# A change to a kernel

A Trainium2 kernel in raw Bass. Each change is traced through the code before it is run; then its result is given, and at the end why.

## The inputs

The reference program's inputs, by name, type and shape:

~~~text
x: float32 [4096, 128]
adj: float32 [4096, 4096]
L0_gnn_W_in: float32 [128, 128]
L0_gnn_W_out: float32 [128, 128]
L2_gnn_weight: float32 [256, 128]
L3_gnn_W: float32 [128, 128]
L3_gnn_b: float32 [128]
~~~

## The kernel

This version passes the check below. Parts that the changes do not touch are left out, as marked.

~~~python
from contextlib import ExitStack
import concourse.bass as bass
from concourse import mybir
P = 128
BANK = 512
F32 = mybir.dt.float32
F32R = mybir.dt.float32r
ALU = mybir.AluOpType
ACT = mybir.ActivationFunctionType
AX = mybir.AxisListType
FLT_MAX = 3.4028234663852886e38
EPS = 1e-5
def gnn_stack_kernel(nc, x_in, adj, w_in, w_out, w_l2, w_l3, b_l3, out):
    N, D = x_in.shape
    assert D == P and N == 4096
    T = N // P
    WIDE = 1024
    SL = N // WIDE
    TS = WIDE // P
    GT = BANK // P
    NG = T // GT
    SUP = N // BANK
    SLOTS = SUP * 4
    LAG = 2
    NRAW = 5
    RING0 = 4
    KEEP = 2
    PAIRS = (T - KEEP) // 2
# ... lines 29 to 31 left out
    adjT = nc.dram_tensor("adjT_scratch", [SL, T, P, WIDE], F32, kind="Internal").ap()
    adjT_v = adjT.rearrange("s t p c -> p s t c")
    ctx = ExitStack()
    with ctx:
        def sb(name, shape, dt=F32):
            return ctx.enter_context(nc.sbuf_tensor(name, shape, dt))
        def sem(name):
            return ctx.enter_context(nc.semaphore(name))
# ... lines 40 to 45 left out
        KEEP_AT = nc.sbuf_base
# ... lines 47 to 61 left out
        rs_part = sb("rs_part", [P, SL, T])
        cs_part = sb("cs_part", [P, SL, TS * SUP])
        rs = sb("rs", [P, T])
        rs_pos = sb("rs_pos", [P, T])
        rs_den = sb("rs_den", [P, T])
        rs_inv = sb("rs_inv", [P, T])
        cs = sb("cs", [P, T])
        cs_pos = sb("cs_pos", [P, TS])
        cs_is0 = sb("cs_is0", [P, TS])
        cs_den = sb("cs_den", [P, TS])
        cs_inv = sb("cs_inv", [P, TS])
        rs_is0 = sb("rs_is0", [P, T])
        c1_raw = sb("c1_raw", [P, T])
# ... lines 75 to 84 left out
        psP = ctx.enter_context(nc.psum_tensor("psP", [P, 2, BANK], F32))
        psT = ctx.enter_context(nc.psum_tensor("psT", [P, 2, BANK], F32))
        psQ = ctx.enter_context(nc.psum_tensor("psQ", [P, 2, BANK], F32))
        psE = ctx.enter_context(nc.psum_tensor("psE", [P, 2, BANK], F32))
# ... lines 89 to 113 left out
        rs_den_ok = sem("rs_den_ok")
        rs_inv_ok = sem("rs_inv_ok")
        c1_step = sem("c1_step")
        a_hi = sem("a_hi")
        a_lo = sem("a_lo")
        a_used = sem("a_used")
        p_half = sem("p_half")
        p_out = sem("p_out")
        e_done = sem("e_done")
        e_used = sem("e_used")
        ln_stats = sem("ln_stats")
        ln_mv = sem("ln_mv")
        ln_eps = sem("ln_eps")
        ln_rstd = sem("ln_rstd")
        ln_shift = sem("ln_shift")
        ln_minus = sem("ln_minus")
        half_ok = sem("half_ok")
        hn_ok = sem("hn_ok")
        pool_late = sem("pool_late")
        hs_hi = sem("hs_hi")
        hs_lo = sem("hs_lo")
        ht_done = sem("ht_done")
        ht_out = sem("ht_out")
        g_done = sem("g_done")
        g_out = sem("g_out")
        g_used = sem("g_used")
        part_out = sem("part_out")
        y_ok = sem("y_ok")
        o_ok = sem("o_ok")
        o_out = sem("o_out")
        def f32(ap):
            return ap.bitcast(F32)
        def cols(t, first, n):
            return t[:, bass.ds(first, n)]
        def base(p):
            return T * SL * (p - 1)
        RAW_PASS0 = [16 * SL * SUP // 2 if s < RING0 else 0 for s in range(NRAW)]
        RAW_CHUNK = PAIRS // NRAW * 16
        PLACES1 = [k % 5 if k < 20 else k % 4 for k in range(T)]
        def place2(n):
            return n % 5
        def turn1(k):
            return next(d for d in range(1, T + 1) if PLACES1[(k - d) % T] == PLACES1[k])
        def turn2(n):
            return 5 if n >= 5 else turn1(n)
        def hi_at(place):
            return hi[:, place, :] if place < 4 else hj_hi[:, :]
        def lo_at(place):
            return lo[:, place, :] if place < 4 else hj_lo[:, :]
        def slot(m):
            return (m + RING0) % NRAW
        def raw_count(kk):
            return RAW_PASS0[slot(kk)] + (kk // NRAW + 1) * 16
        def tile1(oc, k):
            if k < KEEP:
                return keep[:, k, bass.ds(oc * WIDE, WIDE)]
            return raw[:, slot((k - KEEP) // 2), k % 2, :]
        def nat_tile(r, first=0, n=WIDE):
            return raw[:, (r // 2) % RING0, r % 2, first:first + n]
        def nat_landed(J, r):
            return raw_in[(r // 2) % RING0], J * (SUP // 2 * 16) + (r // (2 * RING0) + 1) * 16
        def t_dst(q):
            return stage[:, q % 4, :, :]
        def hn_view(g):
            return acc[:, g * BANK:(g + 1) * BANK]
        def hi_on_act(q, last):
            return q % 4 != 0 if last else q % 2 == 1
        ACT_HI = SLOTS // 2
        LN0, LN1, LN2, LN3 = 0, NG, 2 * NG, 3 * NG
        E0 = 2 * SL + NG
        VISITS = [
            (2, 0, (0, 1, 2, 3), ()), (2, 1, (1, 2, 3, 0), (0,)),
            (2, 2, (2, 3, 0, 1), (0, 1)), (2, 3, (3, 0, 1, 2), (0, 1, 2)),
            (3, 2, (2, 3), ()), (3, 3, (3,), ()), (3, 1, (1, 2, 3), (2, 3)), (3, 0, (0, 2, 3, 1), (1, 2, 3)),
            (4, 3, (3, 2, 1, 0), ()), (4, 2, (3, 2, 1, 0), ()), (4, 1, (1, 0), ()), (4, 0, (0,), ())]
        TILES = [(v, J * TS + j) for v, visit in enumerate(VISITS) for J in visit[2] for j in range(TS)]
        END = [sum(TS * len(visit[2]) for visit in VISITS[:v + 1]) for v in range(len(VISITS))]
        LAST2 = 3
        HOP2 = 8
        TAIL = 19
        EARLY_BLOCKS = VISITS[HOP2 - 1][2][:3]
        EARLY = 1 + len(EARLY_BLOCKS)
        EARLY_PAIR = END[HOP2] // 2 - EARLY
        BOTH = [v for v, visit in enumerate(VISITS) if visit[3]]
        PARTS = [v for v, (p, c, Js, both) in enumerate(VISITS) if len(Js) < SL]
        AFTER0 = dict(rows=(4, 5), add=(7, 10), stats=(9, 12), aggregate=(11, 14), norm=(15, 18), split=(17, 20))
        AFTER1 = dict(rows=(4, 5), add=(7, 9), stats=(11, 13), aggregate=(14, 16), norm=(18, 20), turn=(21, 23),
                      turn_out=(23, 25), w_top=(25, 27), w_top_out=(28, 30))
        LAST1 = dict(AFTER1, stats=(10, 13), aggregate=(12, 15), norm=(16, 19), split=(18, 21))
        STEPS2 = dict(copy=(2, 2), part=(4, 4), rows=(4, 5), add=(6, 8), stats=(10, 12), aggregate=(13, 15),
                      norm=(17, 19), split=(18, 20))
        STEPS3 = dict(copy=(2, 2), part=(4, 4), rows=(4, 5), add=(6, 7),
                      split=(12, 14), silu=(8, 10), out=(12, 14), store=(16, 18))
        SOONER = dict(STEPS2, rows=(1, 2), add=(3, 4), stats=(4, 6), aggregate=(5, 8), norm=(8, 11),
                      split=(9, 12))
        def due(n, step, i):
            for v in range(len(VISITS)):
                steps = STEPS2 if v < LAST2 else SOONER if v == LAST2 else STEPS3
                if step in steps and n == END[v] + steps[step][i]:
                    return v
            return None
        def split_count(p, k):
            if p == 2:
                return NG * 2 + k // GT + 1
            made = [c for q, c, Js, both in VISITS if q == p - 1].index(k // TS)
            return NG * p + 2 * made + k % TS // GT + 1
        def is_early(m):
            return EARLY_PAIR <= m < EARLY_PAIR + EARLY
        def ring_pair(m):
            return m if m < EARLY_PAIR else m - EARLY
        def pair_landed(m):
            if is_early(m):
                return early_in, 16 * (m - EARLY_PAIR + 1)
            return raw_in[slot(ring_pair(m))], SL * RAW_CHUNK + raw_count(ring_pair(m))
        def pair_place(m):
            if is_early(m):
                if m == EARLY_PAIR:
                    return acc[:, 2 * WIDE:4 * WIDE].rearrange("p (t c) -> p t c", c=WIDE)
                J = EARLY_BLOCKS[m - EARLY_PAIR - 1]
                return keep[:, :, J * WIDE:(J + 1) * WIDE]
            return raw[:, slot(ring_pair(m)), :, :]
        def tile2(n):
            return pair_place(n // 2)[:, n % 2, :]
        def product_of(v):
            return psP if v % 2 == 0 else psT
        def chunks_done(v):
            return 2 * SL + v + 1
        def e_index(v, i):
            return E0 + 2 * (SL + v) + i
        def y_view(i):
            return stage[:, 2 + i, 0, :]
        def z_view(i):
            return stage[:, i, 1, :]
        def norm_view(i):
            return stage[:, i, 0, :]
        block = ctx.enter_context(nc.Block())
        @block.sync
        def _(sp):
            def load_super(J, I, guard):
                for half in range(2):
                    s = (2 * I + half) % RING0
                    if guard and half == 0:
                        sp.wait_ge(nat_used, J * SLOTS + I * 4 - 4)
                    sp.dma_start(raw[:, s, :, :],
                                 adj_t[:, 4 * I + 2 * half:4 * I + 2 * half + 2, bass.ds(J * WIDE, WIDE)]
                                 ).then_inc(raw_in[s], 16)
            def store_half(J, I, h):
                sp.wait_ge(t_out, (J * SLOTS + 4 * I + 2 * h + 2) * 2)
                src = stage[:, 2 * h:2 * h + 2, :, :].rearrange("p u b c -> p (u b) c")
                sp.dma_start(adjT_v[:, I // 2, bass.ds(J * TS + 4 * h, 4), (I % 2) * BANK:(I % 2 + 1) * BANK],
                             src).then_inc(stored[h], 16)
            def load_pair(oc, kk):
                sp.dma_start(raw[:, slot(kk), :, :], adj_t[:, KEEP + 2 * kk:KEEP + 2 * kk + 2, bass.ds(oc * WIDE, WIDE)]
                             ).then_inc(raw_in[slot(kk)], 16)
            def slab(J, first=False, last=False):
                for I in range(SUP):
                    if I + 1 < SUP:
                        load_super(J, I + 1, guard=not (first and I == 0))
                    elif not last:
                        load_super(J + 1, 0, guard=True)
                    if last and 1 <= I <= SL:
                        sp.dma_start(keep[:, :, (I - 1) * WIDE:I * WIDE],
                                     adj_t[:, 0:KEEP, (I - 1) * WIDE:I * WIDE]).then_inc(keep_in, 16)
                    if last and I == SUP - 2:
                        load_pair(0, 0)
                    if last and I == SUP - 1:
                        sp.wait_ge(nat_used, SL * SLOTS - 4)
                        load_pair(0, 1)
                        load_pair(0, 2)
                    store_half(J, I, 0)
                    store_half(J, I, 1)
            sp.dma_start(x[:, 0:BANK].rearrange("p (t d) -> p t d", d=P), x_t[:, 0:GT, :]).then_inc(x_loaded[0], 16)
            sp.dma_start(x[:, BANK:WIDE].rearrange("p (t d) -> p t d", d=P), x_t[:, GT:TS, :]).then_inc(x_loaded[1], 16)
            load_super(0, 0, guard=False)
            sp.dma_start(x[:, WIDE:2 * WIDE].rearrange("p (t d) -> p t d", d=P), x_t[:, TS:2 * TS, :]).then_inc(x_loaded[2], 16)
            sp.dma_start(x[:, 2 * WIDE:].rearrange("p (t d) -> p t d", d=P), x_t[:, 2 * TS:, :]).then_inc(x_loaded[3], 16)
            for w, src in ((wi, w_in), (wo, w_out), (w2a, w_l2[0:P, :]), (w2b, w_l2[P:2 * P, :]), (w3, w_l3)):
                sp.dma_start(w[:, :], src).then_inc(w_in_sem, 16)
            sp.dma_start(b3[:, :], b_l3.partition_broadcast(P)).then_inc(w_in_sem, 16)
            slab(0, first=True)
            for J in range(1, SL - 1):
                slab(J)
            slab(SL - 1, last=True)
            def load_chunk(oc, lead):
                for kk in range(PAIRS):
                    if lead and kk < 3:
                        continue
                    if lead and kk < NRAW:
                        if kk == 3:
                            sp.wait_ge(nat_used, SL * SLOTS)
                    elif kk >= NRAW:
                        sp.wait_ge(a_lo, oc * T + KEEP + 2 * (kk - NRAW) + 2)
                    else:
                        sp.wait_ge(a_lo, oc * T - T + KEEP + 2 * (kk + PAIRS - NRAW) + 2)
                    load_pair(oc, kk)
            load_chunk(0, True)
            for oc in range(1, SL):
                load_chunk(oc, False)
            for h in range(2):
                sp.wait_ge(stored[h], 16 * SL * SUP)
            def load_visit_pair(m):
                v, k = TILES[2 * m]
                place = pair_place(m)
                sp.dma_start(place, adjT_v[:, VISITS[v][1], k:k + 2, :]).then_inc(pair_landed(m)[0], 16)
            for m in range(len(TILES) // 2):
                if is_early(m):
                    continue
# ... lines 321 to 325 left out
                for e in range(EARLY):
                    if freed - END[HOP2 - 2] == TS * e + 4:
                        if e == 0:
                            sp.wait_ge(p_out, 2 * chunks_done(HOP2 - 3))
                        else:
                            sp.wait_ge(a_used, base(2) + END[HOP2 - 2] + TS * e)
                        load_visit_pair(EARLY_PAIR + e)
                sp.wait_ge(a_lo, base(2) + freed)
                load_visit_pair(m)
        @block.gpsimd
        def _(pool):
# ... lines 337 to 341 left out
            pool.wait_ge(half_ok, 1)
            def norm_factors(i, index):
                pool.wait_ge(ln_mv, index + 1)
                pool.tensor_scalar(var_eps[:, i, :], meanvar[:, i, :, 1], EPS, None, op0=ALU.add).then_inc(ln_eps, 1)
                pool.wait_ge(ln_eps, index + 1)
                pool.tensor_tensor(rstd[:, i, :], var_eps[:, i, :], minus_half[:, :], ALU.pow).then_inc(ln_rstd, 1)
            def norm_shift(i, index):
                pool.wait_ge(ln_mv, index + 1)
                pool.tensor_scalar(var_eps[:, i, :], meanvar[:, i, :, 1], EPS, None, op0=ALU.add).then_inc(ln_eps, 1)
                pool.tensor_scalar(minus_mean[:, i, :], meanvar[:, i, :, 0], -1.0, None, op0=ALU.mult).then_inc(ln_minus, 1)
                pool.wait_ge(ln_eps, index + 1)
                pool.tensor_tensor(rstd[:, i, :], var_eps[:, i, :], minus_half[:, :], ALU.pow).then_inc(ln_rstd, 1)
                pool.wait_ge(ln_minus, index + 1 - LN1)
                pool.wait_ge(ln_rstd, index + 1)
                pool.tensor_tensor(shift[:, i, :], minus_mean[:, i, :], rstd[:, i, :], ALU.mult).then_inc(ln_shift, 1)
            def slab(J):
                pool.wait_ge(cs_sum, J + 1)
                pool.tensor_scalar(cs_pos[:, :], cols(cs, J * TS, TS), 0.0, None, op0=ALU.max).then_inc(cs_step, 1)
                pool.tensor_scalar(cs_is0[:, :], cols(cs, J * TS, TS), 0.0, None, op0=ALU.is_le).then_inc(cs_step, 1)
                pool.wait_ge(cs_step, 2 * (J + 1))
                if J > 0:
                    pool.wait_ge(cs_inv_ok, J)
                pool.tensor_tensor(cs_den[:, :], cs_pos[:, :], cs_is0[:, :], ALU.add).then_inc(cs_den_ok, 1)
# ... lines 365 to 368 left out
            for I in range(SUP):
                if I >= 2:
                    G = I - 2
                    norm_shift(G % 2, LN1 + G)
                r = slice(GT * I, GT * I + GT)
                pool.wait_ge(rs_sum, I + 1)
                pool.tensor_scalar(rs_pos[:, r], rs[:, r], 0.0, None, op0=ALU.max).then_inc(rs_step, 1)
                pool.tensor_scalar(rs_is0[:, r], rs[:, r], 0.0, None, op0=ALU.is_le).then_inc(rs_step, 1)
                pool.wait_ge(rs_step, 2 * I + 2)
                pool.tensor_tensor(rs_den[:, r], rs_pos[:, r], rs_is0[:, r], ALU.add).then_inc(rs_den_ok, 1)
# ... lines 379 to 394 left out
        def _(act):
            def split_h(g, src, index, func):
                act.wait_ge(hn_ok, index + 1)
                act.activation(h_hi[:, g * BANK:(g + 1) * BANK], src, func).then_inc(hs_hi, 1)
            def split_group(p, g):
                split_h(g, hn_view(g), NG * p + g, ACT.Copy)
            def norm_relu(i, index, first_col, dst):
                act.wait_ge(ln_shift, index + 1 - NG)
                for t in range(GT):
                    ins = act.activation(dst[:, t * P:(t + 1) * P], x[:, first_col + t * P:first_col + (t + 1) * P],
                                         ACT.Relu, scale=rstd[:, i, t:t + 1], bias=shift[:, i, t:t + 1])
                ins.then_inc(hn_ok, 1)
            def norm_group(p, g):
                norm_relu(g % 2, NG * p + g, g * BANK, hn_view(g))
            def natural_hi(J, q, first):
                g = J * SLOTS + q
                if q % 2 == 0:
                    act.wait_ge(*nat_landed(J, q))
                if not (first and q < 2):
                    act.wait_ge(nat_used, g - 1)
                act.activation(hi[:, q % 2, :], nat_tile(q), ACT.Copy,
                               accum_out=rs_part[:, bass.ds(J, 1), q:q + 1].rearrange("p a b -> p (a b)")).then_inc(nat_hi, 1)
            def slab(J, first=False, last=False):
# ... lines 418 to 420 left out
                if not first:
                    for b in range(2):
                        if b == 0:
                            act.wait_ge(p_half, J)
                        else:
                            act.wait_ge(nat_used, J * SLOTS)
                        act.activation(pt[:, b * BANK:(b + 1) * BANK], psP[:, b, :], ACT.Copy).then_inc(p_out, 1)
                for q in range(SLOTS):
                    g = J * SLOTS + q
# ... lines 430 to 435 left out
                    for b in range(2):
                        act.wait_ge(t_done, 2 * g + b + 1)
                        act.activation(t_dst(q)[:, b, :], psT[:, b, :], ACT.Copy,
                                       accum_out=cs_part[:, bass.ds(J, 1), (2 * u + b) * SUP + q // 4:(2 * u + b) * SUP + q // 4 + 1]
                                       .rearrange("p a b -> p (a b)")).then_inc(t_out, 1)
# ... lines 441 to 458 left out
            def copy_product(src, count, ready):
                for b in range(2):
                    if b == 0:
                        act.wait_ge(p_half, count)
                    else:
                        act.wait_ge(*ready)
                    act.activation(pt[:, b * BANK:(b + 1) * BANK], src[:, b, :], ACT.Copy).then_inc(p_out, 1)
            def lead_splits(p, k):
                if p == 2 and k == 3:
# ... lines 468 to 478 left out
            def transposed_norms(c, k):
                for i in range(2):
                    if c < SL and k == AFTER1["norm"][i]:
                        norm_group(2, 2 * (c - 1) + i)
                    if k == AFTER1["turn_out"][i]:
                        act.wait_ge(ht_done, 2 * (c - 1) + i + 1)
                        act.activation(norm_view(i), psT[:, i, :], ACT.Copy).then_inc(ht_out, 1)
                    if k == AFTER1["w_top_out"][i]:
                        act.wait_ge(g_done, 2 * (c - 1) + i + 1)
                        act.activation(z_view(i), psQ[:, i, :], ACT.Copy).then_inc(g_out, 1)
            def chunk(oc, lead=False, last=False):
                for k in range(T):
# ... lines 491 to 501 left out
                    elif not (lead and k == 4):
                        act.wait_ge(a_used, n - turn1(k) + 1)
                    act.activation(hi_at(PLACES1[k]), tile1(oc, k), ACT.Copy).then_inc(a_hi, 1)
                    if k == 1:
                        if lead:
                            copy_product(psP, SL, (nat_used, SL * SLOTS))
                        else:
                            copy_product(psP, SL + oc, (a_used, oc * T))
                    if lead:
                        lead_splits(1, k)
# ... lines 512 to 521 left out
            chunk(SL - 1, last=True)
            for n in range(len(TILES) + TAIL):
                if n < len(TILES):
                    if n % 2 == 0:
                        act.wait_ge(*pair_landed(n // 2))
                    act.wait_ge(a_used, base(2) + n - turn2(n) + 1)
                    act.activation(hi_at(place2(n)), tile2(n), ACT.Copy).then_inc(a_hi, 1)
                if n < T:
                    if n == 1:
                        copy_product(psP, 2 * SL, (a_used, base(2)))
                    lead_splits(2, n)
                    transposed_norms(SL, n)
                v = due(n, "copy", 0)
                if v is not None:
                    if v not in PARTS:
                        copy_product(product_of(v), chunks_done(v), (a_used, base(2) + END[v]))
                v = due(n, "part", 0)
                if v is not None:
                    if v in BOTH:
                        c = VISITS[v][1]
                        if v in PARTS:
                            act.wait_ge(p_out, 2 * chunks_done(v))
                        if v == BOTH[0]:
                            act.wait_ge(hs_lo, 3 * NG)
                        act.wait_ge(a_used, base(2) + END[v])
                        for b in range(2):
                            act.activation(acc[:, c * WIDE + b * BANK:c * WIDE + (b + 1) * BANK], psQ[:, b, :],
                                           ACT.Copy).then_inc(part_out, 1)
                for i in range(2):
                    v = due(n, "silu", i)
                    if v is not None:
                        act.wait_ge(e_used, e_index(v, i) + 1)
                        act.activation(y_view(i), z_view(i), ACT.Silu).then_inc(y_ok, 1)
                    v = due(n, "norm", i)
                    if v is not None:
                        norm_relu(i, LN3 + 2 * v + i, VISITS[v][1] * WIDE + i * BANK, norm_view(i))
                    v = due(n, "split", i)
                    if v is not None and v < HOP2:
                        g = 2 * VISITS[v][1] + i
                        gs = slice(g * BANK, (g + 1) * BANK)
                        if v <= LAST2:
# ... lines 563 to 567 left out
                    v = due(n, "store", i)
                    if v is not None and v >= HOP2:
                        g = 2 * VISITS[v][1] + i
                        act.wait_ge(o_ok, 2 * (v - HOP2) + i + 1)
                        act.dma_start(out_t[:, g * GT:(g + 1) * GT, :],
# ... lines 573 to 575 left out
        def _(dve):
            def ln_a(i, rows):
                for t in range(GT):
                    ins = dve.bn_stats(stats[:, i, t, :], rows(t))
                ins.then_inc(ln_stats, 1)
            def ln_b(i):
                for t in range(GT):
                    ins = dve.bn_aggr(meanvar[:, i, t, :], stats[:, i, t, :])
                ins.then_inc(ln_mv, 1)
            def ln_d(i, index, rows, dst):
                dve.wait_ge(ln_rstd, index + 1)
                for t in range(GT):
                    ins = dve.tensor_scalar(dst(t), rows(t), meanvar[:, i, t, 0:1], rstd[:, i, t:t + 1],
                                            op0=ALU.subtract, op1=ALU.mult)
                ins.then_inc(hn_ok, 1)
            def split_h(g, src, index, relu):
                dve.wait_ge(hs_hi, index + 1)
                gs = slice(g * BANK, (g + 1) * BANK)
                if relu:
                    dve.scalar_tensor_tensor(h_lo[:, gs], src, 0.0, f32(h_hi[:, gs]), op0=ALU.max, op1=ALU.subtract).then_inc(hs_lo, 1)
                else:
                    dve.tensor_tensor(h_lo[:, gs], src, f32(h_hi[:, gs]), ALU.subtract).then_inc(hs_lo, 1)
            def split_group(p, g):
                split_h(g, hn_view(g), NG * p + g, False)
            def x_rows(first_col):
                return lambda t: cols(x, first_col + t * P, P) if not isinstance(first_col, int) \
                    else x[:, first_col + t * P:first_col + (t + 1) * P]
            def scaled_add(e, bank, first_col, inv):
                dve.wait_ge(e_done, e + 1)
                xr = x_rows(first_col)
                for t in range(GT):
                    ins = dve.scalar_tensor_tensor(xr(t), psE[:, bank, t * P:(t + 1) * P], inv(t), xr(t),
                                                   op0=ALU.mult, op1=ALU.add)
                ins.then_inc(e_used, 1)
            def first_rows(g):
                return x_rows(g * BANK)
            def first_hn(g):
                return lambda t: pt[:, (g % 2) * BANK + t * P:(g % 2) * BANK + (t + 1) * P]
            def first_step(g, step):
                i = g % 2
                if step == 0:
                    dve.wait_ge(x_loaded[min(g, 2) if g < 4 else 3], 16)
                    ln_a(i, first_rows(g))
                if step == 1:
                    dve.wait_ge(ln_stats, g + 1)
                    ln_b(i)
                if step == 3:
                    if g >= 2:
                        dve.wait_ge(hs_lo, g - 1)
                    ln_d(i, g, first_rows(g), first_hn(g))
            def natural_lo(J, q):
                g = J * SLOTS + q
                dve.wait_ge(nat_hi, g + 1)
                dve.tensor_tensor(lo[:, q % 2, :], nat_tile(q), f32(hi[:, q % 2, :]), ALU.subtract).then_inc(nat_lo, 1)
            def add_q(J, I, first):
                dve.wait_ge(t_used, J * SLOTS + 4 * I + 4)
                a = acc[:, I * BANK:(I + 1) * BANK]
                if first and I < SUP - 1:
                    dve.tensor_copy(a, psQ[:, I % 2, :]).then_inc(q_added, 1)
                else:
                    if I == SUP - 1:
                        dve.wait_ge(acc_zero, 1)
                    dve.wait_ge(q_added, J * SUP + I + 1 - SUP if I < SUP - 1 else J * SUP + I)
                    dve.tensor_tensor(a, psQ[:, I % 2, :], a, ALU.add).then_inc(q_added, 1)
            def slab(J, first=False, last=False):
                natural_lo(J, 0)
                if first:
                    split_h(1, pt[:, BANK:2 * BANK], LN0 + 1, True)
                for q in range(SLOTS):
# ... lines 645 to 665 left out
                    if not first:
# ... lines 667 to 670 left out
                        if q in (4, 5):
# ... lines 672 to 674 left out
                            scaled_add(2 * (J - 1) + i, i, J * WIDE - WIDE + i * BANK,
                                       lambda t, i=i: cs_inv[:, i * GT + t:i * GT + t + 1])
                    n_act = J * ACT_HI + sum(hi_on_act(r, last) for r in range(q + 1))
                    n_dve = J * (SLOTS - ACT_HI) + sum(not hi_on_act(r, last) for r in range(q + 1))
                    if by_act:
                        dve.wait_ge(t_hi_act, n_act)
# ... lines 681 to 697 left out
                part = cs_part[:, bass.ds(J, 1), :].rearrange("p a (t s) -> p (a t) s", s=SUP)
                dve.reduce_sum(cols(cs, J * TS, TS), part, axis=AX.X).then_inc(cs_sum, 1)
            def row_factors(G):
                dve.wait_ge(rs_den_ok, G + 1)
                r = slice(G * GT, (G + 1) * GT)
                dve.reciprocal(rs_inv[:, r], rs_den[:, r]).then_inc(rs_inv_ok, 1)
            def row_update(G):
                dve.wait_ge(rs_inv_ok, G + 1)
                scaled_add(2 * (SL - 1) + G, G % 2, G * BANK,
                           lambda t: rs_inv[:, G * GT + t:G * GT + t + 1])
            def ln_group(G, step):
                if step == 0:
                    dve.wait_ge(e_used, 2 * (SL - 1) + G + 1)
                    ln_a(G % 2, x_rows(G * BANK))
                if step == 1:
                    dve.wait_ge(ln_stats, LN1 + G + 1)
                    dve.wait_ge(hn_ok, LN1 + G - 1)
                    ln_b(G % 2)
# ... lines 716 to 723 left out
            def last_of_pass0(k):
# ... lines 725 to 745 left out
                if k == 22:
                    dve.wait_ge(c1_step, 1)
                    dve.tensor_scalar(c1_safe[:, :], c1_raw[:, :], FLT_MAX, -FLT_MAX, op0=ALU.min, op1=ALU.max).then_inc(c1_step, 1)
                if k == 24:
                    dve.wait_ge(c1_step, 2)
                    dve.tensor_tensor(c1_ok[:, :], c1_safe[:, :], c1_raw[:, :], ALU.is_equal).then_inc(c1_step, 1)
            def last_chunk(c, k, plan):
                for i in range(2):
                    col = (c - 1) * WIDE + i * BANK
                    if k == plan["add"][i]:
                        if i == 0:
                            dve.wait_ge(pool_late, 1)
                        scaled_add(E0 + 2 * (c - 1) + i, i, col, lambda t: cols(c1, (c - 1) * TS + i * GT + t, 1))
                    if k == plan["stats"][i]:
                        ln_a(i, x_rows(col))
                    if k == plan["aggregate"][i]:
                        ln_b(i)
            def norm_waits(e, ln, k, plan):
                for i in range(2):
                    if k == plan["stats"][i]:
                        dve.wait_ge(e_used, e + i + 1)
                    if k == plan["aggregate"][i]:
                        dve.wait_ge(ln_stats, ln + i + 1)
            def lead_splits(p, k):
                if p == 2 and k == 3:
                    split_group(p, NG - 4)
                if k == 5:
                    split_group(p, NG - 3)
                for i in range(2):
                    if k == (AFTER0 if p == 1 else LAST1)["split"][i]:
                        split_group(p, NG - 2 + i)
# ... lines 777 to 795 left out
            chunk(SL - 1, last=True)
            for n in range(len(TILES) + TAIL):
                if n < T:
                    norm_waits(E0 + 2 * (SL - 1), LN2 + 2 * (SL - 1), n, LAST1)
                for i in range(2):
                    v = due(n, "stats", i)
                    if v is not None:
                        dve.wait_ge(e_used, e_index(v, i) + 1)
                    v = due(n, "aggregate", i)
                    if v is not None:
                        dve.wait_ge(ln_stats, LN3 + 2 * v + i + 1)
                if n < len(TILES):
                    dve.wait_ge(a_hi, base(2) + n + 1)
                    dve.tensor_tensor(lo_at(place2(n)), tile2(n), f32(hi_at(place2(n))),
                                      ALU.subtract).then_inc(a_lo, 1)
                if n < T:
                    lead_splits(2, n)
                    last_chunk(SL, n, LAST1)
                v = due(n, "copy", 0)
                if v is not None and v in PARTS:
                    c = VISITS[v][1]
                    dve.wait_ge(part_out, 2 * (BOTH.index(max(w for w in BOTH if VISITS[w][1] == c and w < v)) + 1))
                    for b in range(2):
                        if b == 0:
                            dve.wait_ge(p_half, chunks_done(v))
                        else:
                            dve.wait_ge(a_used, base(2) + END[v])
                        bs = slice(b * BANK, (b + 1) * BANK)
                        dve.tensor_tensor(pt[:, bs], product_of(v)[:, b, :], acc[:, c * WIDE + b * BANK:c * WIDE + (b + 1) * BANK],
                                          ALU.add).then_inc(p_out, 1)
                for i in range(2):
                    v = due(n, "add", i)
                    if v is not None:
                        col = VISITS[v][1] * WIDE + i * BANK
                        dve.wait_ge(e_done, e_index(v, i) + 1)
                        if v <= LAST2:
# ... lines 832 to 837 left out
                    v = due(n, "stats", i)
                    if v is not None:
                        ln_a(i, x_rows(VISITS[v][1] * WIDE + i * BANK))
                    v = due(n, "aggregate", i)
                    if v is not None:
                        ln_b(i)
                    v = due(n, "split", i)
                    if v is not None and v < HOP2:
                        dve.wait_ge(hs_hi, 3 * NG + 2 * v + i + 1)
                        g = 2 * VISITS[v][1] + i
                        gs = slice(g * BANK, (g + 1) * BANK)
                        if v <= LAST2:
# ... lines 850 to 852 left out
                    v = due(n, "out", i)
                    if v is not None and v >= HOP2:
                        g = 2 * VISITS[v][1] + i
                        gs = slice(g * BANK, (g + 1) * BANK)
                        dve.wait_ge(y_ok, 2 * (v - LAST2 - 1) + i + 1)
                        dve.tensor_tensor(x[:, gs], y_view(i), x[:, gs], ALU.add).then_inc(o_ok, 1)
        @block.tensor
        def _(pe):
            def product(dst, w_hi, w_lo, m_hi, m_lo, first, last):
                pe.matmul(dst, w_hi, m_hi, start=first, stop=False)
                pe.matmul(dst, w_hi, m_lo, start=False, stop=False)
                return pe.matmul(dst, w_lo, m_hi, start=False, stop=last)
            half = [slice(b * BANK, (b + 1) * BANK) for b in range(2)]
            def tile_product(k, r, first, last, copied, dst=psP, w_hi=h_hi, w_lo=h_lo):
                wh, wl = w_hi[:, k * P:(k + 1) * P], w_lo[:, k * P:(k + 1) * P]
                r_hi, r_lo = hi_at(r), lo_at(r)
                if first or last:
                    for b in range(2):
                        if first and copied is not None:
                            pe.wait_ge(p_out, 2 * copied - 1 + b)
                        end = product(dst[:, b, :], wh, wl, r_hi[:, half[b]], r_lo[:, half[b]], first, last)
                        if last and b == 0:
                            end.then_inc(p_half, 1)
                    return end
                return both_banks(dst, r, wh, wl, False, False)
            def both_banks(dst, r, wh, wl, first, last):
                for m, opens in ((hi_at(r), first), (lo_at(r), False)):
                    for b in range(2):
                        pe.matmul(dst[:, b, :], wh, m[:, half[b]], start=opens, stop=False)
                for b in range(2):
                    end = pe.matmul(dst[:, b, :], wl, hi_at(r)[:, half[b]], start=False, stop=last)
                return end
            def rows(i, t):
                return pt[:, i * BANK + t * P:i * BANK + (t + 1) * P]
            def row_product(bank, src, w):
                for t in range(GT):
                    end = pe.matmul(psE[:, bank, t * P:(t + 1) * P], src(t), w[:, :], start=True, stop=True)
                end.then_inc(e_done, 1)
            pe.wait_ge(ident_ok, 1)
            def q_product(J, q, hj):
# ... lines 893 to 897 left out
                for b in range(2):
                    j = 2 * u + b
                    wh, wl = hj(j)
                    bs = slice(b * BANK, (b + 1) * BANK)
                    end = product(psQ[:, I % 2, :], wh, wl, hi[:, 2 + q % 2, bs], lo[:, 2 + q % 2, bs],
                                  first=(j == 0), last=(j == TS - 1))
                end.then_inc(t_used, 1)
            def transposes(J, q):
                g = J * SLOTS + q
# ... lines 907 to 910 left out
                for b in range(2):
# ... lines 912 to 914 left out
                    for r in range(4):
                        end = pe.transpose(psT[:, b, r * P:(r + 1) * P],
                                           nat_tile(4 * I + r, j * P, P), ident[:, :])
                    end.then_inc(t_done, 1)
            def slab(J, first=False, last=False):
                def hj(j):
                    cs_j = slice((J * TS + j) * P, (J * TS + j + 1) * P)
                    return h_hi[:, cs_j], h_lo[:, cs_j]
                for q in range(SLOTS + LAG):
                    g = J * SLOTS + q
                    I, u = q // 4, q % 4
                    if q < SLOTS:
                        if q > 0:
                            transposes(J, q)
                        if first and u == 0:
                            pe.wait_ge(hs_lo, I + 1)
                        pe.wait_ge(nat_lo, g + 1)
                        tile_product(q, q % 2, q == 0, q == SLOTS - 1,
                                     None if first else J).then_inc(nat_used, 1)
                    if q == SLOTS + LAG - 1 and not last:
                        transposes(J + 1, 0)
                    if q >= LAG:
                        q_product(J, q - LAG, hj)
                    if not first and q in (2, 3):
                        i = q - 2
                        pe.wait_ge(p_out, 2 * J - 1 + i)
                        row_product(i, lambda t, i=i: rows(i, t), wo)
                    if last and u == 3 and 1 <= I < SUP:
                        G = I - 1
                        e = 2 * (SL - 1) + G
                        pe.wait_ge(q_added, J * SUP + G + 1)
                        pe.wait_ge(e_used, e - 1)
                        row_product(G % 2, lambda t, G=G: acc[:, G * BANK + t * P:G * BANK + (t + 1) * P], wi)
            transposes(0, 0)
            slab(0, first=True)
            pe.wait_ge(w_in_sem, 16 * 6)
            for J in range(1, SL - 1):
                slab(J)
            slab(SL - 1, last=True)
            def last_of_pass0(k):
                if k == 2:
                    G = NG - 1
                    pe.wait_ge(q_added, SL * SUP)
                    pe.wait_ge(e_used, 2 * SL + NG - 4)
                    row_product(G % 2, lambda t: acc[:, G * BANK + t * P:G * BANK + (t + 1) * P], wi)
                for i in range(2):
                    if k == 4 + i:
                        pe.wait_ge(p_out, 2 * SL - 1 + i)
                        pe.wait_ge(e_used, 2 * SL + NG - 3 + i)
                        row_product(i, lambda t: rows(i, t), wo)
            def last_chunk(c, k):
                for i in range(2):
                    if k == 4 + i:
                        pe.wait_ge(p_out, 2 * (SL + c) - 1 + i)
                        pe.wait_ge(e_used, E0 + 2 * (c - 1) + i - 1)
                        for t in range(GT):
                            end = pe.transpose(psE[:, i, t * P:(t + 1) * P], rows(i, t), ident[:, :])
                        end.then_inc(e_done, 1)
                    if k == AFTER1["turn"][i]:
                        pe.wait_ge(hn_ok, LN2 + 2 * (c - 1) + i + 1)
                        first = (2 * (c - 1) + i) * BANK
                        for t in range(GT):
                            end = pe.transpose(psT[:, i, t * P:(t + 1) * P], acc[:, first + t * P:first + (t + 1) * P], ident[:, :])
                        end.then_inc(ht_done, 1)
                    if k == AFTER1["w_top"][i]:
                        pe.wait_ge(ht_out, 2 * (c - 1) + i + 1)
                        for t in range(GT):
                            end = pe.matmul(psQ[:, i, t * P:(t + 1) * P], stage[:, i, 0, t * P:(t + 1) * P], w2a[:, :],
                                            start=True, stop=True)
                        end.then_inc(g_done, 1)
            def chunk(oc, lead=False, last=False):
                for k in range(T):
                    if lead and k % GT == 0:
                        pe.wait_ge(hs_lo, NG + k // GT + 1)
                    pe.wait_ge(a_lo, oc * T + k + 1)
                    tile_product(k, PLACES1[k], k == 0, k == T - 1, SL + oc).then_inc(a_used, 1)
                    if lead:
                        last_of_pass0(k)
                    else:
                        last_chunk(oc, k)
            chunk(0, lead=True)
            for oc in range(1, SL - 1):
                chunk(oc)
            chunk(SL - 1, last=True)
            for n in range(len(TILES) + TAIL):
                if n < len(TILES):
                    v, k = TILES[n]
                    p, c, Js, both = VISITS[v]
                    first, last = n == END[v] - TS * len(Js), n == END[v] - 1
                    if k % GT == 0:
                        pe.wait_ge(hs_lo, split_count(p, k))
                    pe.wait_ge(a_lo, base(2) + n + 1)
                    if k // TS in both:
                        if k % GT == 0:
                            pe.wait_ge(hs_lo, split_count(p + 1, k))
                        opens = n == END[v] - TS * len(both)
                        if opens and v == BOTH[0]:
                            pe.wait_ge(g_out, 2 * SL)
                        elif opens:
                            pe.wait_ge(part_out, 2 * BOTH.index(v))
                        u_hi, u_lo = (g_hi, g_lo) if p == 2 else (h_hi, h_lo)
                        both_banks(psQ, place2(n), u_hi[:, k * P:(k + 1) * P], u_lo[:, k * P:(k + 1) * P], opens, last)
                    w_hi, w_lo = (g_hi, g_lo) if p == 3 else (h_hi, h_lo)
                    if first and v == 1:
                        pe.wait_ge(ht_out, 2 * SL)
                    tile_product(k, place2(n), first, last, None if v == 1 else chunks_done(max(v - 2, -1)),
                                 product_of(v), w_hi, w_lo).then_inc(a_used, 1)
                if n < T:
                    last_chunk(SL, n)
                for i in range(2):
                    v = due(n, "rows", i)
                    if v is not None:
                        pe.wait_ge(p_out, 2 * chunks_done(v) - 1 + i)
                        pe.wait_ge(e_used, e_index(v, i) - 1)
                        row_product(i, lambda t: rows(i, t), w2b if v <= LAST2 else w3)
_OUTS = [((4096, 128), "float32")]
_INS = ["x", "adj", "L0_gnn_W_in", "L0_gnn_W_out", "L2_gnn_weight", "L3_gnn_W", "L3_gnn_b"]
def kernel(**inputs):
    import numpy as _np
    import concourse.bacc as _bacc
    from concourse import mybir as _mybir
    from concourse.bass_utils import run_bass_kernel_spmd as _run
    nc = _bacc.Bacc("TRN2", target_bir_lowering=False, num_devices=1)
    arrays, args = {}, []
    for name in _INS:
        a = _np.ascontiguousarray(inputs[name])
        arrays[f"in_{name}_dram"] = a
        args.append(nc.dram_tensor(f"in_{name}_dram", a.shape, _mybir.dt.from_np(a.dtype), kind="ExternalInput").ap())
    for i, (shape, dtype) in enumerate(_OUTS):
        dt = _mybir.dt.from_np(_np.dtype(dtype))
        args.append(nc.dram_tensor(f"out_{i}_dram", shape, dt, kind="ExternalOutput").ap())
    gnn_stack_kernel(nc, *args)
    r = _run(nc, [arrays], core_ids=[0])
    return r.results[0]["out_0_dram"]
~~~

## The check

Each version is built for the chip and then run in the instruction-level simulator with its race detector on. The run must end, and the outputs must be finite and agree with the reference within bounds. A version can fail by a data race, a semaphore race, a deadlock, NaN or inf, wrong values, a read of memory that it has not written, or a refusal by the build. The simulator fills memory that was never written with NaN and refuses most reads of bytes that still belong to an earlier tile.

## Change 1, to the kernel above

~~~diff
--- before.py
+++ after.py
@@ -186,8 +186,14 @@
             (2, 2, (2, 3, 0, 1), (0, 1)), (2, 3, (3, 0, 1, 2), (0, 1, 2)),
             (3, 2, (2, 3), ()), (3, 3, (3,), ()), (3, 1, (1, 2, 3), (2, 3)), (3, 0, (0, 2, 3, 1), (1, 2, 3)),
             (4, 3, (3, 2, 1, 0), ()), (4, 2, (3, 2, 1, 0), ()), (4, 1, (1, 0), ()), (4, 0, (0,), ())]
-        TILES = [(v, J * TS + j) for v, visit in enumerate(VISITS) for J in visit[2] for j in range(TS)]
-        END = [sum(TS * len(visit[2]) for visit in VISITS[:v + 1]) for v in range(len(VISITS))]
+        BLOCKS = [(v, J) for v, visit in enumerate(VISITS) for J in visit[2]]
+        ahead = BLOCKS.index((4, 3))
+        BLOCKS.remove((6, 1))
+        BLOCKS.insert(ahead, (6, 1))
+        TILES = [(v, J * TS + j) for v, J in BLOCKS for j in range(TS)]
+        FIRST = [min(n for n, tile in enumerate(TILES) if tile[0] == v) for v in range(len(VISITS))]
+        END = [max(n for n, tile in enumerate(TILES) if tile[0] == v) + 1 for v in range(len(VISITS))]
+        SUMS = [0, 1, 0, 1, 0, 2, 1, 0, 1, 0, 1, 0]
         LAST2 = 3
         HOP2 = 8
         TAIL = 19
@@ -235,7 +241,9 @@
         def tile2(n):
             return pair_place(n // 2)[:, n % 2, :]
         def product_of(v):
-            return psP if v % 2 == 0 else psT
+            return (psP, psT, psQ)[SUMS[v]]
+        def sum_before(v):
+            return max((w for w in range(v) if SUMS[w] == SUMS[v]), default=-1)
         def chunks_done(v):
             return 2 * SL + v + 1
         def e_index(v, i):
@@ -1000,25 +1008,36 @@
                 if n < len(TILES):
                     v, k = TILES[n]
                     p, c, Js, both = VISITS[v]
-                    first, last = n == END[v] - TS * len(Js), n == END[v] - 1
+                    first, last = n == FIRST[v], n == END[v] - 1
                     if k % GT == 0:
                         pe.wait_ge(hs_lo, split_count(p, k))
                     pe.wait_ge(a_lo, base(2) + n + 1)
-                    if k // TS in both:
+                    opens = both and n == END[v] - TS * len(both)
+                    def next_pass():
                         if k % GT == 0:
                             pe.wait_ge(hs_lo, split_count(p + 1, k))
-                        opens = n == END[v] - TS * len(both)
                         if opens and v == BOTH[0]:
                             pe.wait_ge(g_out, 2 * SL)
                         elif opens:
                             pe.wait_ge(part_out, 2 * BOTH.index(v))
+                        if opens and v == 6:
+                            pe.wait_ge(p_out, 2 * chunks_done(5))
                         u_hi, u_lo = (g_hi, g_lo) if p == 2 else (h_hi, h_lo)
-                        both_banks(psQ, place2(n), u_hi[:, k * P:(k + 1) * P], u_lo[:, k * P:(k + 1) * P], opens, last)
+                        return both_banks(psQ, place2(n), u_hi[:, k * P:(k + 1) * P], u_lo[:, k * P:(k + 1) * P],
+                                          opens, last)
+                    if k // TS in both and not opens:
+                        next_pass()
                     w_hi, w_lo = (g_hi, g_lo) if p == 3 else (h_hi, h_lo)
                     if first and v == 1:
                         pe.wait_ge(ht_out, 2 * SL)
-                    tile_product(k, place2(n), first, last, None if v == 1 else chunks_done(max(v - 2, -1)),
-                                 product_of(v), w_hi, w_lo).then_inc(a_used, 1)
+                    if first and v == 5:
+                        pe.wait_ge(part_out, 2 * (BOTH.index(3) + 1))
+                    end = tile_product(k, place2(n), first, last,
+                                       None if v in (1, 5) else chunks_done(sum_before(v)),
+                                       product_of(v), w_hi, w_lo)
+                    if k // TS in both and opens:
+                        end = next_pass()
+                    end.then_inc(a_used, 1)
                 if n < T:
                     last_chunk(SL, n)
                 for i in range(2):
~~~

### Trace

1. The diff, hunk by hunk.
   - Tile order: block (6,1) moves in front of (4,3). `TILES`, `END` and the new `FIRST` follow. `SUMS` assigns a PSUM pair to each visit.
   - `product_of` can return `psQ`. `sum_before` gives the previous visit on the same pair.
   - PE loop: `first` comes from `FIRST`. The side product becomes `next_pass()`, run after the main product when it opens. There are new waits on `p_out` (visit 6) and `part_out` (visit 5), and `a_used` is incremented by the last matmul.

2. Tile numbers. Visits 0 to 3 take 16 blocks, tiles 0..127, so END[3]=128. Then:
   - (4,2) is 128..135, (6,1) is 136..143, (4,3) is 144..151
   - (5,3) is 152..159, (6,2) is 160..167, (6,3) is 168..175
   - visit 7 is 176..207

   Thus END[4] moves from 144 to 152 and END[5] from 152 to 160. END[6]=176 and later values are unchanged. EARLY_PAIR = 240/2-4 = 116 as before. Visits still end in order 4, 5, 6, so `p_half` and `p_out` keep their numbering.

3. Does visit 6 open `psT` at tile 136 over live data? `sum_before(6)` is 3 and `chunks_done(3)` is 12, so bank b waits for `p_out` 23+b. ACT makes those at n=END[3]+2=130, which needs `a_used` only up to base+128. Visit 4 on `psP` waits for visit 2's copy. Both openings are ordered by their waits.

4. Does visit 5 open `psQ` at 152 safely? `part_out` >= 2*(2+1)=6 covers visit 3's copy of `psQ` into `acc`, issued at n=132. Its `start=True` falls on both banks through the `first` branch. Visit 6's side product is `opens` at 176-16=160 and reopens `psQ` after `p_out` >= 2*14=28, visit 5's copy by DVE at n=162. The banks are handed over correctly.

5. Can that `p_out` 28 wait be met? At PE tile 160, tiles up to 159 are done, so `a_used` is base+160. ACT at n needs base+n-4, which lets it run to n=164. DVE at 162 needs `a_hi` for 162, `p_half` 14, `part_out` 6 and `a_used` base+160, all available. The wait is reachable, and this is also why the main product goes first.

6. The weights of the side product at tile 160: p=3, `both`=(2,3), k=16. `next_pass` waits `hs_lo` on `split_count(4, 16)`. Pass 3 order is [2,3,1,0] and index of 2 is 0, giving 8*4+0+0+1=33. Visit 4's splits produce 3*8+2*4+i+1 = 33 and 34. STEPS3 `split=(12, 14)` puts them at END[4]+12=164 and END[4]+14=166; with the old END they were 156 and 158. For 33, ACT and DVE must reach n=164, which needs `a_used` base+160. That is met. DVE's `add` for visit 4 at 158/159 relies on PE rows at 156/157, already issued. So tile 160 gets through.

7. Tile 164 is k=20, so `k % GT == 0` again and `k // TS` = 2 is in `both`. PE waits `hs_lo` >= `split_count(4, 20)` = 32+0+1+1 = 34. This wait is in `next_pass()`, before the rows section of iteration 164. The increment to 34 is DVE's split for visit 4, i=1, at n=166. ACT can reach 166: it needs `a_used` base+162, and 163 tiles or more are done.

8. What does DVE do at n=166 before that split? Its printed body is one `for i in range(2)` loop holding add, stats, aggregate, split and out.
   - i=0: `due(166, "add", 0)` is END[5]+6=166, so v=5. The line `dve.wait_ge(e_done, e_index(v, i) + 1)` runs. With E0=2*4+8=16, e_index(5,0)=16+2*9=34, so it wants `e_done` 35.
   - i=1: `due(166, "split", 1)` is END[4]+14=166, so v=4, and only here does `hs_lo` reach 34.

9. Who raises `e_done` to 35? At this count, only a PE row product. Visit 4's rows give 33 and 34 (e_index(4,1)+1=34). Visit 5's first row product is at END[5]+4=164, written in PE iteration n=164 after the tile's products and `last_chunk`. PE therefore reaches it only after `wait_ge(hs_lo, 34)` at tile 164.

10. The cycle: PE tile 164 waits for `hs_lo` 34. DVE reaches that split only past its i=0 `e_done` 35 wait. `e_done` 35 comes from PE's rows after tile 164. Could another increment break it? `hs_lo` increments are all on DVE in program order. The left-out DVE lines 832 to 837 come after the `e_done` wait in the same branch, and lines 850 to 852 are in the split branch; neither precedes it. Both engines keep their streams in order. For contrast, the old numbers had the splits at 156 and 158, the PE rows at 156, and the first side-product tile at 160. There PE passed the rows before needing `hs_lo` 34.

11. Remaining places. `pt` reuse: visit 5's copy at 162 follows DVE's `e_done` waits at 158/159 for visit 4's rows. `acc` chunk 1: ACT's part copy at 180 waits `p_out` for visit 6 first. SP's early loads use END[6]=176, unchanged. The `raw` ring still runs in tile order; lines 321 to 325 are left out, so `freed` is not judged. No earlier printed conflict appears. The left-out lines of `chunk`, `slab`, `transposes`, `q_product`, `lead_splits` and `last_of_pass0` are not judged; they concern earlier passes.

12. Weighing: the PSUM handovers are closed by `p_out` and `part_out` waits. The shift of END[4] and END[5] by eight tiles, while block (6,2) stays at 160, puts the pass-4 split of visit 4 behind visit 5's add on DVE. The cycle depends only on program order and exact counts, so it holds on every schedule. The forecast is that the run stops in a deadlock with PE at tile 164 and DVE at step 166 of the final loop.

Verdict before the run: it deadlocks (chance of passing: 3 in 100).

### Result

The version deadlocked.

~~~text
DeadlockException: Deadlock detected!
simulate(): machine quiescent with 43 timeline(s) still parked — deadlock:
  core 0 I-11996: parked on SemWait { wait: SyncWait { sync_type: semaphore, id: 153, ant_name: Some("hs_lo"), wait_mode: sem_ge_imm, wait_value: Some(34), wait_reg: None }, receive_overhead_ns: 29 }
  core 0 I-13284: parked on SemWait { wait: SyncWait { sync_type: semaphore, id: 96, ant_name: Some("barrier_Pool_Activation_PE_DVE_SP_gather"), wait_mode: sem_ge_imm, wait_value: Some(4), wait_reg: None }, receive_overhead_ns: 8 }
  core 0 I-3335: parked on SemWait { wait: SyncWait { sync_type: semaphore, id: 142, ant_name: Some("e_used"), wait_mode: sem_ge_imm, wait_value: Some(35), wait_reg: None }, receive_overhead_ns: 8 }
~~~

## Trying a fix

Step 10 already finds the cycle. The parked wait for `hs_lo` 34 is PE's at tile 164. The parked wait for `e_used` 35 is ACT's `silu` of visit 5 at step 168, behind DVE's blocked `add`. The second split must precede DVE step 166.

~~~diff
--- before.py
+++ after.py
@@ -210,5 +210,5 @@
                       norm=(17, 19), split=(18, 20))
         STEPS3 = dict(copy=(2, 2), part=(4, 4), rows=(4, 5), add=(6, 7),
-                      split=(12, 14), silu=(8, 10), out=(12, 14), store=(16, 18))
+                      split=(12, 13), silu=(8, 10), out=(12, 14), store=(16, 18))
         SOONER = dict(STEPS2, rows=(1, 2), add=(3, 4), stats=(4, 6), aggregate=(5, 8), norm=(8, 11),
                       split=(9, 12))
~~~

Visit 4's second split moves to step 165, which needs `a_used` only up to base+161, so `hs_lo` reaches 34 before DVE asks for `e_done` 35. Tiles 168 and 172 need 35 and 36, made at 172 and 173 within the lead of ACT. The split still follows `silu` at step 162 and precedes visit 5's add at 167. The left-out split lines and a hidden race remain the main risks. Chance of passing: 86 in 100.

The patched version passed the check.

The run confirms the cycle at tile 164 is gone and no second fault follows in the simulator; the patched version was not run on a chip. The patch cures the fault and keeps the new block order. It gives up one step between `silu` and the second split in visits 4 to 7. "must precede DVE step 166" is too strict: preceding visit 5's i=0 `add` inside that step would do, and so would issuing visit 5's first rows on PE before its wait for `hs_lo` 34.

## Why change 1 failed

The rule comes from the code: each engine runs its stream in order, so a wait must not stand in front of an instruction of its own engine that the wait depends on, directly or through other engines. Before the change, PE issued the rows that DVE's next `add` needed ahead of the first tile of visit 6's side product, so neither split of visit 4 was awaited in front of them.

A chip would hang too (not run): the Trainium skill's page Debugging Trainium Hangs lists an unsatisfiable set of semaphore waits as a cause of hangs.

The trace in hindsight. The forecast of a deadlock was right, with the real cause. Steps 6 to 9 decided it, and their counts agree with the code. Step 8 describes DVE's printed body too narrowly: the subtraction and an earlier loop of waits come first, but at n=166 only the subtraction is due there, and ACT meets its wait for `a_hi`.

Step 12 is wrong that the shift puts visit 4's second split behind visit 5's `add`. Before the change both were due at 158, in the same order, since both ENDs moved by eight. What the shift moved is PE's first row product of visit 5, from 156 to 164, behind the wait for `hs_lo` 34, which stayed at tile 164.

Step 5's remark that reachability "is also why the main product goes first" is a guess: the wait for `p_out` 28 needs `a_used` only up to base+160, which tile 159 already gives.

The failing run settles that PE got past its waits at tile 160. It also settles that DVE made visit 5's copy at 162, because tile 160 waits for `p_out` 28. ACT's part copy at 180, in step 11, was first reached by the patched version, which completed it without a reported race. The left-out lines that set `freed` stay unread, though the patched version ran through them.

To carry over. When blocks are reordered and side work is scheduled at offsets from each visit's END, recompute every offset and check that no engine waits for a step that sits behind another engine's wait on the first engine's own later work, directly or through further engines, including the order within one iteration.
